# Router logits computed with the gate weights stationary in four column groups, then copied to SBUF and transposed back, with new hand-offs between TensorE, ScalarE and VectorE

A Trainium2 kernel in raw Bass, reviewed for correctness before it was run.

## The reference

~~~python
import numpy as np
import jax
import jax.numpy as jnp
def _softmax(x, axis=-1):
    return jax.nn.softmax(x, axis=axis)
def _gelu(x):
    return jax.nn.gelu(x, approximate=True)
def _silu(x):
    return jax.nn.silu(x)
def _sigmoid(x):
    return jax.nn.sigmoid(x)
def _layernorm(x, axis=-1, eps=1e-05):
    m = jnp.mean(x, axis=axis, keepdims=True)
    v = jnp.var(x, axis=axis, keepdims=True)
    return (x - m) / jnp.sqrt(v + eps)
def _scatter_add(tgt, idx, src, axis=0):
    return tgt.at[idx].add(src)
def _segment_sum(src, seg, n):
    return jax.ops.segment_sum(src, seg, n)
kernel_name = 'mk_seq_postln_d1_jaxref_r4_0c1eed'
def setup_inputs(seed: int=0):
    np.random.seed(seed)
    _w = jnp.asarray
    def _L0_attn_setup():
        import jax, jax.numpy as jnp
        import numpy as np
        B, T, D = (8, 1024, 256)
        LN_EPS = 1e-05
        def _diagonal_ssm_layer(x, Wd, bd, Wi, bi, gamma, beta):
            decays = jax.nn.sigmoid(jnp.einsum('btd,de->bte', x, Wd) + bd)
            inj = jnp.einsum('btd,de->bte', x, Wi) + bi
            def step(h, di):
                d, i = di
                h = d * h + i
                return (h, h)
            h0 = jnp.zeros((x.shape[0], x.shape[2]), dtype=x.dtype)
            _, states = jax.lax.scan(step, h0, (decays.transpose(1, 0, 2), inj.transpose(1, 0, 2)))
            states = states.transpose(1, 0, 2)
            mean = jnp.mean(states, axis=-1, keepdims=True)
            var = jnp.var(states, axis=-1, keepdims=True)
            normed = (states - mean) * jax.lax.rsqrt(var + LN_EPS) * gamma + beta
            return normed + x
        key = jax.random.key(seed)
        k0, k1, k2 = jax.random.split(key, 3)
        scale = 0.02
        x = jax.random.normal(k0, (B, T, D), dtype=jnp.float32)
        Wd = jax.random.normal(k1, (D, D), dtype=jnp.float32) * scale
        bd = jnp.full((D,), 1.4, dtype=jnp.float32)
        Wi = jax.random.normal(k2, (D, D), dtype=jnp.float32) * scale
        bi = jnp.zeros((D,), dtype=jnp.float32)
        gamma = jnp.ones((D,), dtype=jnp.float32)
        beta = jnp.zeros((D,), dtype=jnp.float32)
        return {'x': x, 'Wd': Wd, 'bd': bd, 'Wi': Wi, 'bi': bi, 'gamma': gamma, 'beta': beta}
    _L0_attn_in = _L0_attn_setup()
    def _L0_ffn_setup():
        import jax, jax.numpy as jnp
        import numpy as np
        E, K = (8, 4)
        B, S, D = (4, 256, 256)
        H = D * 2 * 4 // 3
        def _swiglu(u, w1, w2, w3):
            h = jnp.einsum('...d,hd->...h', u, w1)
            v = jnp.einsum('...d,hd->...h', u, w2)
            return jnp.einsum('...h,dh->...d', jax.nn.sigmoid(h) * h * v, w3)
        key = jax.random.key(seed)
        ks = jax.random.split(key, 9)
        std = 0.02
        return {'x': jax.random.normal(ks[0], (B, S, D), jnp.float32), 'Wg': jax.random.normal(ks[1], (E, D), jnp.float32) * std, 'routing_bias': jnp.zeros((E,), jnp.float32), 'W1': jax.random.normal(ks[2], (E, H, D), jnp.float32) * std, 'W2': jax.random.normal(ks[3], (E, H, D), jnp.float32) * std, 'W3': jax.random.normal(ks[4], (E, D, H), jnp.float32) * std, 'Ws1': jax.random.normal(ks[5], (H, D), jnp.float32) * std, 'Ws2': jax.random.normal(ks[6], (H, D), jnp.float32) * std, 'Ws3': jax.random.normal(ks[7], (D, H), jnp.float32) * std}
    _L0_ffn_in = _L0_ffn_setup()
    _d = {'L0_attn_x': _L0_attn_in['x'], 'L0_attn_Wd': _L0_attn_in['Wd'], 'L0_attn_bd': _L0_attn_in['bd'], 'L0_attn_Wi': _L0_attn_in['Wi'], 'L0_attn_bi': _L0_attn_in['bi'], 'L0_attn_gamma': _L0_attn_in['gamma'], 'L0_attn_beta': _L0_attn_in['beta'], 'L0_ffn_Wg': _L0_ffn_in['Wg'], 'L0_ffn_routing_bias': _L0_ffn_in['routing_bias'], 'L0_ffn_W1': _L0_ffn_in['W1'], 'L0_ffn_W2': _L0_ffn_in['W2'], 'L0_ffn_W3': _L0_ffn_in['W3'], 'L0_ffn_Ws1': _L0_ffn_in['Ws1'], 'L0_ffn_Ws2': _L0_ffn_in['Ws2'], 'L0_ffn_Ws3': _L0_ffn_in['Ws3']}
    _x0 = _d['L0_attn_x']
    _d['L0_attn_x'] = jax.random.normal(jax.random.fold_in(jax.random.key(seed), 1), (2, 2048, 256), dtype=_x0.dtype)
    del _x0
    return _d
def reference(L0_attn_x, L0_attn_Wd, L0_attn_bd, L0_attn_Wi, L0_attn_bi, L0_attn_gamma, L0_attn_beta, L0_ffn_Wg, L0_ffn_routing_bias, L0_ffn_W1, L0_ffn_W2, L0_ffn_W3, L0_ffn_Ws1, L0_ffn_Ws2, L0_ffn_Ws3):
    def _L0_attn_ref(x, Wd, bd, Wi, bi, gamma, beta):
        import jax, jax.numpy as jnp
        import numpy as np
        B, T, D = (8, 1024, 256)
        LN_EPS = 1e-05
        def _diagonal_ssm_layer(x, Wd, bd, Wi, bi, gamma, beta):
            decays = jax.nn.sigmoid(jnp.einsum('btd,de->bte', x, Wd) + bd)
            inj = jnp.einsum('btd,de->bte', x, Wi) + bi
            def step(h, di):
                d, i = di
                h = d * h + i
                return (h, h)
            h0 = jnp.zeros((x.shape[0], x.shape[2]), dtype=x.dtype)
            _, states = jax.lax.scan(step, h0, (decays.transpose(1, 0, 2), inj.transpose(1, 0, 2)))
            states = states.transpose(1, 0, 2)
            mean = jnp.mean(states, axis=-1, keepdims=True)
            var = jnp.var(states, axis=-1, keepdims=True)
            normed = (states - mean) * jax.lax.rsqrt(var + LN_EPS) * gamma + beta
            return normed + x
        return _diagonal_ssm_layer(x, Wd, bd, Wi, bi, gamma, beta)
    def _L0_ffn_ref(x, Wg, routing_bias, W1, W2, W3, Ws1, Ws2, Ws3):
        import jax, jax.numpy as jnp
        import numpy as np
        E, K = (8, 4)
        B, S, D = (4, 256, 256)
        H = D * 2 * 4 // 3
        def _swiglu(u, w1, w2, w3):
            h = jnp.einsum('...d,hd->...h', u, w1)
            v = jnp.einsum('...d,hd->...h', u, w2)
            return jnp.einsum('...h,dh->...d', jax.nn.sigmoid(h) * h * v, w3)
        gate = jnp.einsum('bsd,ed->bse', x, Wg) + routing_bias
        _, top_idx = jax.lax.top_k(gate, K)
        mask = jax.nn.one_hot(top_idx, E, dtype=gate.dtype).sum(-2)
        masked_gate = jnp.where(mask > 0, gate, -jnp.inf)
        probs = jax.nn.softmax(masked_gate, axis=-1)
        weights = probs * mask
        out = _swiglu(x, Ws1, Ws2, Ws3)
        h1 = jnp.einsum('bsd,ehd->ebsh', x, W1)
        h2 = jnp.einsum('bsd,ehd->ebsh', x, W2)
        eo = jnp.einsum('ebsh,edh->ebsd', jax.nn.sigmoid(h1) * h1 * h2, W3)
        out = out + jnp.einsum('ebsd,bse->bsd', eo, weights)
        return out
    x = L0_attn_x
    x = _layernorm(x + _L0_attn_ref(x, L0_attn_Wd, L0_attn_bd, L0_attn_Wi, L0_attn_bi, L0_attn_gamma, L0_attn_beta), axis=-1)
    x = _layernorm(x + _L0_ffn_ref(x, L0_ffn_Wg, L0_ffn_routing_bias, L0_ffn_W1, L0_ffn_W2, L0_ffn_W3, L0_ffn_Ws1, L0_ffn_Ws2, L0_ffn_Ws3), axis=-1)
    return x
_drawn_inputs = setup_inputs
def setup_inputs(seed=0):
    import zlib
    import numpy as np
    out = dict(_drawn_inputs(seed))
    spreads = {'L0_attn_bd': (1.399999976158142, 0.2),
     'L0_attn_bi': (0.0, 0.1),
     'L0_attn_gamma': (1.0, 0.2),
     'L0_attn_beta': (0.0, 0.1),
     'L0_ffn_routing_bias': (0.0, 0.8)}
    factors = {'L0_ffn_Wg': 5.618,
     'L0_ffn_W1': 4.065,
     'L0_ffn_W2': 3.999,
     'L0_ffn_W3': 4.004,
     'L0_ffn_Ws1': 3.615,
     'L0_ffn_Ws2': 3.563,
     'L0_ffn_Ws3': 3.561}
    for name, (base, spread) in spreads.items():
        noise = np.random.default_rng([zlib.crc32(name.encode()), seed]).standard_normal(out[name].shape)
        drawn = base * np.exp(spread * noise) if base else spread * noise
        out[name] = jnp.asarray(drawn.astype(out[name].dtype))
    for name, factor in factors.items():
        out[name] = (out[name] * factor).astype(out[name].dtype)
    return out
~~~

## The kernel before

This version passed the check below.

Parts that the change does not touch are left out, as marked.

~~~python
from contextlib import ExitStack
import numpy as np
import concourse.bass as bass
from concourse import mybir
P = 128
ALU = mybir.AluOpType
ACT = mybir.ActivationFunctionType
F32 = mybir.dt.float32
F16 = mybir.dt.float16
U32 = mybir.dt.uint32
AX_X = mybir.AxisListType.X
I32 = mybir.dt.int32
LN_EPS = 1e-5
TT = 512
JT = TT // P
TB = 256
JB = TB // P
TL = 384
JL = TL // P
XS = 16.0
WS = 64.0
def dims(H, D):
# ... lines 23 to 33 left out
def build(nc, xT, x_tok, small, wpack, out):
    E1 = wpack.shape[0]
    E = E1 - 1
    K = 4
    N, D = x_tok.shape
    B = 2
    H = 682
    FC, REM, KD = dims(H, D)
    NC = FC + 1
    NT = N // P
    NSTEP = N // TT
    AHEAD = 2
    EARLY = NSTEP - AHEAD
    NS = N // TB
    S1 = 9
    SA = S1 * JB // JL
    assert SA * JL == S1 * JB
    S2 = NS - S1
    NR = (K * N // P + 2 * E) // JB
    MW = KD * (2 * FC + 1) * P
    DW = NC * D
    HVS = 4
    SLOTS = 3
    GS = 3
    FLIGHT = 3
    FIELD_BITS = 7
    FIELD = 1 << FIELD_BITS
    R2 = 64
    Q = 32
    QV = REM - Q
    MIXED = [(0, Q + 2 * QV), (R2, R2 + Q)]
    BIG = 32768.0
    GW = E + K
    CHOSEN = 3.0e38
    PAST = -3.0e38
    EARLY_TILES = NT - JT
    EARLY_CHOSEN = 8
    OG, OB, OR, OC, OGW = 0, D, 2 * D, 2 * D + E, 2 * D + E + 4
    OW = OGW + KD * E
    SM = OW + 2 * KD * D
    NG = K * N // P + 2 * E
    LOADS = 16 * (JL + 1)
    TAIL_BANK = 3
# ... lines 77 to 79 left out
    OWN = [[], [0, 1], [2], [3], [4], [5], [6]]
    EXTRA = [0, 2, 2, 3, 2, 0, 0]
    assert OWN[-1]
    assert len(EXTRA) == S2 and sum(EXTRA) == S1 and sorted(sum(OWN, [])) == list(range(S2))
    RW = D + E
    xs = nc.dram_tensor("rows_by_place", [NG * P, RW], F32, kind="Internal").ap()
    xs_values = xs[:, 0:D].bitcast(F16)
    ctx = ExitStack()
    with ctx:
        def sb(name, shape, dt):
            return ctx.enter_context(nc.sbuf_tensor(name, shape, dt))
        def sem(name):
            return ctx.enter_context(nc.semaphore(name))
        sm = sb("sm", [P, SM], F32)
        ident = sb("ident", [P, P], F32)
        tri = sb("tri", [P, P], F16)
        ones = sb("ones", [P, P], F16)
# ... lines 97 to 99 left out
        y_rows = sb("y_rows", [P, NT, RW], F32)
        y_values = y_rows[:, :, 0:D].bitcast(F16)
        y_hl = y_values.rearrange("p n (s d) -> p n s d", s=2)
        y_weights = y_rows[:, :, D:RW]
        work = sb("work", [P, 13, KD * TT], F32)
        def kt(n):
            return work[:, n, :].rearrange("p (k t) -> p k t", k=KD)
        def jd(n):
            return work[:, n, :].rearrange("p (j d) -> p j d", j=JT)
        xt, dec, inj, st, u, zr = ([v(2 * n + b) for b in range(B)]
                                   for n, v in enumerate((kt, kt, kt, kt, jd, jd)))
        yT = kt(12)
        SETW = (MW + DW) // (KD * TT) + 1
        assert 2 * SETW <= 10
        neg_half = sb("neg_half", [P, 2 * JT], F32)
        low_row = sb("low_row", [P, 1], F32)
        low_sign = sb("low_sign", [P, 1], F32)
        start_state = sb("start_state", [P, 1], F32)
        half_beta = sb("half_beta", [P, D], F32)
        stat1 = [sb(f"stat1{b}", [P, JT, 3], F32) for b in range(B)]
        stat2 = [sb(f"stat2{b}", [P, JT, 3], F32) for b in range(B)]
        ve = sb("ve", [P, JT], F32)
        rs1 = [sb(f"rs1{b}", [P, JT], F32) for b in range(B)]
        rs2 = [sb(f"rs2{b}", [P, JT], F32) for b in range(B)]
        nm2 = sb("nm2", [P, JT], F32)
        nb2 = [sb(f"nb2{b}", [P, JT], F32) for b in range(B)]
        gate_room = sb("gate_room", [P, NT, GW], F32)
        gate = gate_room[:, :, 0:E]
        chosen = sb("chosen", [P, NT, GW], F32)
        top = sb("top", [P, NT, 8], F32)
        best = sb("best", [P, NT, 8], F32)
        ex = sb("ex", [P, NT, E], F32)
        es = sb("es", [P, NT], F32)
        iota_r = sb("iota_r", [P, JB], F32)
        mask_h = sb("mask_h", [P, NT, E], F16)
        seg = sb("seg", [P, E, NT], F32)
        tot, inc = (work[:, 11, n * NT * E:(n + 1) * NT * E].rearrange("p (e t) -> p e t", e=E) for n in range(2))
        key = work[:, 11, 2 * NT * E:3 * NT * E].rearrange("p (t e) -> p t e", e=E)
        place = sb("place", [P, K, NT], U32)
        one8 = sb("one8", [P, E], F32)
        cnt = sb("cnt", [P, 8, E], F32)
        cnt_i = sb("cnt_i", [P, 3, E], I32)
        pair_n = sb("pair_n", [P, E // 2], F32)
        blocks = sb("blocks", [P, E], I32)
        pairs = sb("pairs", [P, E // 2], I32)
        pad = sb("pad", [P, E, JB], F32)
        past_limit = sb("past_limit", [P, E, JB], F32)
        pad_at = sb("pad_at", [P, E, JB], U32)
        stage = sb("stage", [P, MW + DW], F32)
        wshared = sb("wshared", [P, 2 * (MW + DW)], F16)
        def weight_set(flat):
            return (flat[:, 0:2 * MW].rearrange("p (s n) -> p s n", s=2),
                    flat[:, 2 * MW:2 * (MW + DW)].rearrange("p (s n) -> p s n", s=2))
# ... lines 153 to 155 left out
        SH = 2
        xb = ([sb(f"xb{n}", [P, 2 * KD, TB], F16) for n in range(2)]
              + [sb(f"xb_odd{n}", [P, 2 * KD, TB], F16) for n in range(2)]
              + [sb(f"xb_tail{n}", [P, 2 * KD, TL], F16) for n in range(2)])
        sil = sb("sil", [P, SLOTS, TL], F32)
        g32 = sb("g32", [P, SLOTS, TL], F32)
        g_hi = sb("g_hi", [P, NC, TL], F16)
        g_lo = sb("g_lo", [P, FC, TL], F16)
        eb = sb("eb", [P, JL, D], F32)
        row_weights = ([sb(f"row_weights{n}", [P, JB, E], F32) for n in range(2)]
# ... lines 166 to 169 left out
        psA = ctx.enter_context(nc.psum_tensor("psA", [P, 4, 512], F32))
        psB = ctx.enter_context(nc.psum_tensor("psB", [P, 2, 512], F32))
        psC = ctx.enter_context(nc.psum_tensor("psC", [P, 2, 512], F32))
# ... lines 173 to 181 left out
        bases_written = sem("bases_written")
        consts_ready = sem("consts_ready")
        pool_steps = sem("pool_steps")
        convert_steps = sem("convert_steps")
        products_ready = sem("products_ready")
        products_read = sem("products_read")
        table_loaded = sem("table_loaded")
        dve_steps = sem("dve_steps")
        u_filled = [sem(f"u_filled{b}") for b in range(B)]
        residual_ready = sem("residual_ready")
        half_beta_ready = sem("half_beta_ready")
        shared_high_ready = sem("shared_high_ready")
        shared_low_ready = sem("shared_low_ready")
        states_ready = sem("states_ready")
        states_turned = sem("states_turned")
        states_read = sem("states_read")
        moments1_ready = sem("moments1_ready")
        moments2_ready = sem("moments2_ready")
        rstd1_ready = sem("rstd1_ready")
        rstd2_ready = sem("rstd2_ready")
        first_normed = sem("first_normed")
        y_ready = sem("y_ready")
        y_high_ready = sem("y_high_ready")
        y_low_ready = sem("y_low_ready")
        yT_ready = sem("yT_ready")
        yT_turned = sem("yT_turned")
        logits_summed = sem("logits_summed")
        logits_ready = sem("logits_ready")
        shifted_ready = sem("shifted_ready")
        exps_ready = sem("exps_ready")
        early_steps = sem("early_steps")
        route_steps = sem("route_steps")
        mask_ready = sem("mask_ready")
        ranks_ready = sem("ranks_ready")
        blocks_ready = sem("blocks_ready")
        places_ready = sem("places_ready")
        pad_places_ready = sem("pad_places_ready")
        payload_ready = sem("payload_ready")
        scattered = [[sem(f"scattered{k}_{i}") for i in range(FLIGHT if k == 0 else 2)] for k in range(K)]
        pads_written = [sem(f"pads_written{e}") for e in range(E)]
        weight_set_ready = sem("weight_set_ready")
        first_high_ready = sem("first_high_ready")
        first_low_ready = sem("first_low_ready")
        rows_marked = sem("rows_marked")
        sets_free = sem("sets_free")
        xb_loaded = sem("xb_loaded")
        spare_filled = sem("spare_filled")
        up_ready = sem("up_ready")
        silu_ready = sem("silu_ready")
        gated_ready = sem("gated_ready")
        gated_high_ready = sem("gated_high_ready")
        high_doubled = sem("high_doubled")
        gated_low_ready = sem("gated_low_ready")
# ... lines 235 to 257 left out
        def gated_rows(g, c, r, end, T):
            if isinstance(g, int) and g < 2 or c % SLOTS == 0:
                return g32[r:end, c % SLOTS, 0:T]
            return psC[r:end, c % SLOTS - 1, 0:T]
        block = ctx.enter_context(nc.Block())
        gamma = sm[:, OG:OG + D]
# ... lines 264 to 266 left out
        bi = sm[:, OC + 2:OC + 4]
        wg = sm[:, OGW:OGW + KD * E]
        HALF = 2 * KD * P
        wdi = sm[:, OW:SM].rearrange("p (m w k e) -> p m w k e", m=KD, w=2, k=KD)
        NCONST = 13
        WARM = 10
        BRIDGE = 6
        steps = range(NSTEP)
        MP = MW // 4
        pieces = [(a * MP, MP) for a in range(4)] + [(MW, DW // 2), (MW + DW // 2, DW // 2)]
        UP_PIECES = 4
# ... lines 278 to 281 left out
        LOW_ORDER = [*range(0, NSTEP, B), *range(1, NSTEP, B)]
# ... lines 283 to 302 left out
        def pair_rows(eng, p):
# ... lines 304 to 309 left out
            return [(eng.snap(n[0] >> 1), eng.snap(n[0] & 1), first, None),
                    (eng.snap(n[1] >> 1), eng.snap(n[1] & 1), eng.snap(first + ((n[0] + 1) >> 1)), None)]
        def early_slot(i):
            return 4 + (SA - i) % 2
        def late_slot(i):
            return (i - S1) % 2
        def expert_blocks(eng, w, row, run):
# ... lines 317 to 326 left out
            with eng.If(odd > 0):
                run(TL, eng.snap(first + full), None if group is None else eng.snap(group + JB * full), 4 + w)
        def blocks_until(eng, e):
            full, odd, first, _ = expert_row(eng, e)
            return eng.snap(eng.snap(first + full) + odd)
        FINISH = [[S1 + q for q in OWN[i]] + list(range(sum(EXTRA[:i]), sum(EXTRA[:i + 1]))) for i in range(S2)]
        LOTS = [i for i in range(S2) if FINISH[i]]
        POOL_LOT = len(LOTS) - 2
        ORDER = []
# ... lines 336 to 346 left out
        def _(sp):
# ... lines 348 to 371 left out
            def load_ahead(i):
                sp.wait_ge(y_low_ready, max(low_rank(step_of(n)) for n in range(JL * i, JL * (i + 1))))
                load_shared(i, JL * i, JL, early_slot(i))
            def load_turned(s):
                if s >= B:
# ... lines 377 to 394 left out
            for s in steps:
                if B <= s + 1 < NSTEP:
                    fill_residual(s + 1)
                if s + AHEAD + 1 < NSTEP:
                    load_turned(s + AHEAD + 1)
                if s == 1:
# ... lines 401 to 406 left out
            def load_rows(T, b, group, slot):
                room_for(SA + b)
                J = T // P
# ... lines 410 to 430 left out
        def _(pool):
            pool.memset(zeros[:, :], 0.0).then_inc(consts_ready, 1)
            pool.memset(ones[:, :], 1.0).then_inc(consts_ready, 1)
            pool.memset(ident[:, :], 0.0).then_inc(bases_written, 1)
            pool.memset(tri[:, :], 1.0).then_inc(bases_written, 1)
            pool.memset(seg[:, :, :], 1.0).then_inc(bases_written, 1)
            pool.wait_ge(bases_written, 3)
            pool.affine_select(out=ident[:, :], in_=ident[:, :], compare_op=ALU.not_equal, fill=1.0, base=0,
                               pattern=[[-1, P]], channel_multiplier=1).then_inc(consts_ready, 1)
            pool.affine_select(out=tri[:, :], in_=tri[:, :], compare_op=ALU.is_gt, fill=0.0, base=0,
# ... lines 441 to 509 left out
            for s in steps:
                rstd1(s)
                if B <= s + 1 < NSTEP:
                    add_x(s + 1)
                rstd2(s)
# ... lines 515 to 531 left out
            def convert(n, w):
                t = conversion(n)
                for i in range(2 * len(pieces)):
                    convert_step(t, n, w, i)
            pool.wait_ge(products_ready, 4 * NSTEP)
            pool.wait_ge(states_turned, 2 * NSTEP)
            pool.wait_ge(first_normed, NSTEP)
            pool.sem_inc(sets_free, 1)
            pool.wait_ge(rows_marked, 8)
# ... lines 541 to 645 left out
        def _(act):
# ... lines 647 to 650 left out
            act.wait_ge(small_loaded, 16)
            def acts(s, ms=range(KD)):
                b = s % B
                if s >= B:
                    act.wait_ge(states_ready, 2 * (s - B) + 2)
                for m in ms:
                    act.wait_ge(products_ready, 4 * s + 2 * m + 1)
                    act.activation(dec[b][:, m, :], psA[:, 2 * m, :], ACT.Sigmoid, bias=bd[:, m:m + 1])\
                        .then_inc(products_read, 1)
                    act.wait_ge(products_ready, 4 * s + 2 * m + 2)
                    act.activation(inj[b][:, m, :], psA[:, 2 * m + 1, :], ACT.Identity, bias=bi[:, m:m + 1])\
                        .then_inc(products_read, 1)
            def normed(s):
                b = s % B
                g0 = tok(s) // P
                act.wait_ge(rstd2_ready, s + 1)
                for j in range(JT):
                    last = act.activation(y[:, g0 + j, :], zr[b][:, j, :], ACT.Identity,
                                          scale=rs2[b][:, j:j + 1], bias=nb2[b][:, j:j + 1])
                last.then_inc(y_ready, 1)
                act.wait_ge(y_ready, s + 1)
                act.activation(y_hl[:, g0:g0 + JT, 0, :], y[:, g0:g0 + JT, :], ACT.Copy, scale=XS)\
                    .then_inc(y_high_ready, 1)
            def turned(s):
                act.wait_ge(yT_turned, s + 1)
                act.activation(yT, psC[:, :, :], ACT.Copy).then_inc(yT_ready, 1)
            def shared_high(i):
                a, m = pieces[i]
                if i == 0:
                    act.wait_ge(weights_loaded, 16)
                act.activation(parts_of(SH, a, m)[0], stage[:, a:a + m], ACT.Copy, scale=WS)\
                    .then_inc(shared_high_ready, 1)
            for s in range(AHEAD):
                acts(s)
            for s in steps:
                if s:
                    normed(s - 1)
                if s + AHEAD < NSTEP:
                    acts(s + AHEAD, [0])
                if s:
                    turned(s - 1)
                if s + AHEAD < NSTEP:
                    acts(s + AHEAD, [1])
                if s < len(pieces):
                    shared_high(s)
            def last_rows():
                normed(NSTEP - 1)
                turned(NSTEP - 1)
            def ffn_block(g, T=TB, ahead=None, beside=None):
                def silu(c):
                    act.wait_ge(up_ready, NC * g + c + 1)
                    act.wait_ge(gated_ready, NC * g + c + 1 - SLOTS + HVS)
                    n = P if c < FC else R2
                    r0 = 0 if c < FC else R2
                    act.activation(sil[r0:r0 + n, c % SLOTS, 0:T], psA[0:n, chunk_bank(c, T), 0:T], ACT.Silu,
                                   scale=1.0 / (XS * WS)).then_inc(silu_ready, 1)
                def high(c):
                    act.wait_ge(gated_ready, NC * g + c + 1 + HVS)
                    n = P if c < FC else R2
                    act.activation(g_hi[0:n, c, 0:T], gated_rows(g, c, 0, n, T), ACT.Copy).then_inc(gated_high_ready, 1)
                    if c == FC:
                        act.wait_ge(gated_high_ready, NC * g + c + 1)
                        act.activation(g_hi[R2 + Q:P, c, 0:T], g_hi[0:Q, c, 0:T], ACT.Copy).then_inc(high_doubled, 1)
                first = 2 if ahead else 1
                for c in range(first):
                    silu(c)
                if ahead:
                    ahead()
                for c in range(first, NC):
                    if beside:
                        beside(c - 1)
                    if ahead:
                        high(c - first)
                        silu(c)
                    else:
# ... lines 726 to 729 left out
            def expert_rows(e, T, b, group, slot):
# ... lines 731 to 734 left out
                J = T // P
                for j in range(J):
                    last = act.activation(eb[:, j, :], down_sum(j), ACT.Copy,
                                          scale=row_weights[slot][:, j, e:e + 1])
                last.then_inc(down_read, 1)
                act.wait_ge(down_read, b + SA + 2)
                r0 = nc.s_assert_within(act.snap(group * P), 0, (NG - J) * P)
                act.dma_start(xs[bass.ds(r0, T), 0:D].rearrange("(j p) d -> p j d", p=P), eb[:, 0:J, :])\
                    .then_inc(rows_stored, 16)
            def first_high(i):
                a, m = pieces[i]
                if i == 0:
                    act.wait_ge(weights_loaded, 32)
                    act.wait_ge(states_ready, 2 * NSTEP)
                act.activation(parts_of(0, a, m)[0], stage[:, a:a + m], ACT.Copy, scale=WS)\
                    .then_inc(first_high_ready, 1)
            ffn_block(0, TL, ahead=last_rows)
            ffn_block(1, TL)
            act.wait_ge(shifted_ready, 1)
            act.activation(ex[:, :, :], ex[:, :, :], ACT.Exp).then_inc(exps_ready, 1)
# ... lines 755 to 765 left out
            for g in range(2, SA):
                ffn_block(g, TL, beside=first_high_beside(g))
            act.wait_ge(blocks_ready, 1)
            for e in range(E):
# ... lines 770 to 773 left out
            BESIDE = 3
# ... lines 775 to 811 left out
        def _(pe):
            def products(s, ms=range(KD)):
# ... lines 814 to 816 left out
                for m in ms:
                    if s == 0:
                        pe.wait_ge(wdi_loaded[m], 16)
                    if s == 0 and m == 0:
# ... lines 821 to 824 left out
                        for w in range(2):
                            for k in range(1, KD):
                                last = pe.matmul(psA[:, w, :], wdi[:, 0, w, k, :], xt[0][:, k, :],
                                                 start=False, stop=(k == KD - 1))
                            last.then_inc(products_ready, 1)
                        continue
                    for w in range(2):
# ... lines 832 to 834 left out
                        for k in range(KD):
                            last = pe.matmul(psA[:, q, :], wdi[:, m, w, k, :], xt[b][:, k, :],
                                             start=(k == 0), stop=(k == KD - 1))
                        last.then_inc(products_ready, 1)
            def states(s):
                b = s % B
                pe.wait_ge(states_ready, 2 * s + 2)
                for h in range(2):
                    if s:
                        pe.wait_ge(states_read, 2 * (s - 1) + h + 1)
                    for j in range(2):
                        for m in range(KD):
                            t0 = (2 * h + j) * P
                            last = pe.transpose(psB[:, h, j * D + m * P:j * D + (m + 1) * P],
                                                st[b][:, m, t0:t0 + P], ident[:, :])
                    last.then_inc(states_turned, 1)
            def y_turned(s):
                g0 = tok(s) // P
                if s:
                    pe.wait_ge(logits_ready, s)
                if s >= EARLY - 1:
                    for _ in range(BRIDGE):
                        pe.matmul(psC[:, 0, :], ones[:, :], zeros[:, 0:D].bitcast(F16), start=True, stop=True)
                pe.wait_ge(y_ready, s + 1)
                for k in range(KD):
                    for j in range(JT):
                        last = pe.transpose(psC[:, k, j * P:(j + 1) * P], y[:, g0 + j, k * P:(k + 1) * P], ident[:, :])
                last.then_inc(yT_turned, 1)
            def gates(s):
                pe.wait_ge(yT_ready, s + 1)
                for j in range(JT):
                    for k in range(KD):
                        last = pe.matmul(psC[:, 0, j * E:(j + 1) * E], yT[:, k, j * P:(j + 1) * P],
                                         wg[:, k * E:(k + 1) * E], start=(k == 0), stop=(k == KD - 1))
                last.then_inc(logits_summed, 1)
            def ranks():
                pe.wait_ge(mask_ready, 1)
                m = mask_h[:, :, :].rearrange("p t e -> p (t e)")
                pe.matmul(psC[:, 1, 0:NT * E], tri[:, :], m, start=True, stop=True)
                pe.matmul(psC[:, 1, NT * E:2 * NT * E], ones[:, :], m, start=True, stop=True).then_inc(ranks_ready, 1)
            def up(w, g, chunks, T=TB, slot=0, beside=None):
                W = wa[w][:, :, :].rearrange("p s (k c n) -> p s k c n", k=KD, n=P)
                def side(dst, ci):
                    for k in range(KD):
                        for n, (ws, xs_) in enumerate([(0, 0), (0, 1), (1, 0)]):
                            last = pe.matmul(dst, W[:, ws, k, ci, :], xb[slot][:, KD * xs_ + k, 0:T],
                                             start=(k == 0 and n == 0), stop=(k == KD - 1 and n == 2))
                    return last
                pe.wait_ge(xb_loaded, LOADS * g + LOADS)
                for c in chunks:
                    if T <= TB:
                        before = c - 4 if c >= 4 else (c + 4 if c + 4 < NC else c) - NC
                    else:
                        before = c - 2 if c >= 2 else (-1 if c == 0 else TAIL_BANK - NC)
                    pe.wait_ge(gated_ready, NC * g + before + 1 + HVS)
                    if c == (TAIL_BANK if T <= TB else TAIL_BANK // 2):
                        pe.wait_ge(down_read, g + 1)
                    last = side(psA[:, chunk_bank(c, T), 0:T], 2 * c)
                    if c < FC:
                        last = side(second_product(c, T), 2 * c + 1)
                    last.then_inc(up_ready, 1)
                    if beside:
                        beside(c)
            def down(w, g, T=TB):
                W3 = w3[w][:, :, :].rearrange("p s (c d) -> p s c d", d=D)
                for c in range(NC):
# ... lines 901 to 903 left out
                    for j in range(T // P):
# ... lines 905 to 909 left out
                        else:
                            last = pe.matmul(o, g_hi[:, c, j * P:(j + 1) * P], W3[:, 1, c, :], start=False, stop=True)
                last.then_inc(down_ready, 1)
            def ffn_block(w, g, T=TB, slot=0, between=None, beside=None):
                up(w, g, range(NC), T, slot, beside)
                if between:
                    between()
# ... lines 917 to 951 left out
            def expert_turns(w, beside):
# ... lines 953 to 960 left out
                with pe.If_ne(odd_of[w][pe.engine], 0):
                    past = pe.snap(past_of[w], donate=True, min_val=SA, max_val=SA + NR)
                    ffn_block(w, past, TL, 4 + w, beside=beside)
            pe.wait_ge(consts_ready, 2)
            for _ in range(WARM):
                pe.matmul(psC[:, 0, :], ones[:, :], zeros[:, 0:D].bitcast(F16), start=True, stop=True)
            products(0)
            products(1, [0])
            pe.wait_ge(small_loaded, 16)
            pe.wait_ge(consts_ready, NCONST)
            states(0)
            products(1, [1])
            for s in steps:
                if s == EARLY:
                    pe.wait_ge(products_read, 4 * NSTEP)
                if s + AHEAD < NSTEP:
                    products(s + AHEAD, [0])
                if s:
                    y_turned(s - 1)
                if s + AHEAD < NSTEP:
                    products(s + AHEAD, [1])
                if s == EARLY:
                    pe.wait_ge(shared_low_ready, UP_PIECES)
                if s >= EARLY:
                    up(SH, 0, [s - EARLY], TL, early_slot(0))
                if s:
                    gates(s - 1)
                if s + 1 < NSTEP:
                    states(s + 1)
            y_turned(NSTEP - 1)
            up(SH, 0, [2], TL, early_slot(0))
            gates(NSTEP - 1)
            up(SH, 0, [3, 4, 5], TL, early_slot(0))
            pe.wait_ge(states_read, 2 * NSTEP)
            pe.wait_ge(shared_low_ready, len(pieces) + len(MIXED))
            down(SH, 0, TL)
            pe.wait_ge(logits_ready, NSTEP)
            ffn_block(SH, 1, TL, early_slot(1), between=ranks)
            def read_sizes(c):
                if c == 0:
                    pe.wait_ge(blocks_ready, 1)
                    for regs in (first_of[1], past_of[1], odd_of[1]):
                        nc.regs_mov(regs, SA)
                if c < E // 2:
                    load_pair(c)
                if c > 0:
                    read_first(pair_words[0], c - 1)
            assert E // 2 <= NC
            for g in range(2, SA):
                ffn_block(SH, g, TL, early_slot(g), beside=read_sizes if g == SA - 1 else None)
            pe.wait_ge(first_low_ready, len(pieces) + len(MIXED))
            pe.sem_inc(weight_set_ready, 1)
            with pe.Fori(0, E // 2) as p:
                counted(pe, weight_set_ready, 2 * p + 1)
                expert_turns(0, lambda c: read_second(pair_words[0], c))
                counted(pe, weight_set_ready, 2 * p + 2)
                expert_turns(1, lambda c: read_first(pair_words[1], c))
                for p0 in range(E // 2 - 1):
                    nc.regs_mov(pair_words[p0], pe.snap(pair_words[p0 + 1], min_val=1, max_val=(NT + 1) * FIELD ** 2 - 1))
            nc.regs_alu(late_of, past_of[1], odd_of[1], ALU.add)
            late = pe.snap(late_of, donate=True, min_val=SA, max_val=SA + NR)
            for i in range(S1, NS):
                ffn_block(SH, late + (i - S1), slot=late_slot(i))
        @block.vector
        def _(dve):
# ... lines 1026 to 1047 left out
            def first_norm(s):
# ... lines 1049 to 1059 left out
                for j in range(JT):
                    ins = dve.scalar_tensor_tensor(zr[b][:, j, :], psB[:, j // 2, (j % 2) * D:(j % 2 + 1) * D],
                                                   stat1[b][:, j, 1:2], gamma, ALU.subtract, ALU.mult)
                    if j % 2:
                        ins.then_inc(states_read, 1)
                if s + 1 < NSTEP:
                    scan(s + 1, 1)
                dve.wait_ge(states_read, 2 * s + 2)
# ... lines 1068 to 1080 left out
            def low_rows(s):
                g0 = tok(s) // P
                dve.wait_ge(y_high_ready, s + 1)
                dve.scalar_tensor_tensor(y_hl[:, g0:g0 + JT, 1, :], y[:, g0:g0 + JT, :], XS,
                                         y_hl[:, g0:g0 + JT, 0, :], ALU.mult, ALU.subtract).then_inc(y_low_ready, 1)
            def low_half(s, h):
                g0 = tok(s) // P + JB * h
                dve.wait_ge(y_high_ready, s + 1)
                ins = dve.scalar_tensor_tensor(y_hl[:, g0:g0 + JB, 1, :], y[:, g0:g0 + JB, :], XS,
                                               y_hl[:, g0:g0 + JB, 0, :], ALU.mult, ALU.subtract)
                if h:
                    ins.then_inc(y_low_ready, 1)
            def shared_low(i):
                a, m = pieces[i]
                hi, lo = parts_of(SH, a, m)
                dve.wait_ge(shared_high_ready, i + 1)
                full = whole(a, m)
                dve.scalar_tensor_tensor(lo, stage[:, a:a + m], WS, hi, ALU.mult, ALU.subtract)\
                    .then_inc(shared_low_ready, 1)
                if full < m:
                    dve.wait_ge(shared_low_ready, i + 1)
                    for r, end in MIXED:
                        dve.tensor_copy(lo[r:end, full:m], hi[r:end, full:m]).then_inc(shared_low_ready, 1)
            def logits(s):
                g0 = tok(s) // P
                dve.wait_ge(logits_summed, s + 1)
                dve.tensor_tensor(gate[:, g0:g0 + JT, :], psC[:, 0, 0:JT * E].rearrange("p (t e) -> p t e", e=E),
                                  rb.unsqueeze(1).to_broadcast([P, JT, E]), ALU.add).then_inc(logits_ready, 1)
            ngroup, turns, nblock, upto, b_upto, start, limit, tail = (cnt[:, n, :] for n in range(8))
            flat = "p e t -> p (e t)"
            def largest(lo, hi):
                for n in range(lo, hi):
                    ins = dve.max(top[:, n, :], gate[:, n, :])
                t.add(ins)
                t.wait()
                t.add(dve.tensor_copy(best[:, lo:hi, 0:K], top[:, lo:hi, 0:K]))
                t.wait()
            def choose(lo, hi):
                for n in range(lo, hi):
                    ins = dve.match_replace(chosen[:, n, :], best[:, n, :], gate_room[:, n, :], CHOSEN)
                t.add(ins)
            def chosen_early():
                dve.wait_ge(logits_ready, NSTEP - 1)
                largest(0, EARLY_TILES)
                choose(0, EARLY_CHOSEN)
            def chosen_late():
                dve.wait_ge(logits_ready, NSTEP)
                largest(EARLY_TILES, NT)
                choose(EARLY_CHOSEN, NT)
                t.wait()
                dve.tensor_single_scalar(mask_h[:, :, :], chosen[:, :, 0:E], CHOSEN, ALU.is_equal)\
                    .then_inc(mask_ready, 1)
            def shift():
                dve.tensor_tensor(ex[:, :, :], gate[:, :, :], top[:, :, 0:1].to_broadcast([P, NT, E]), ALU.subtract)\
                    .then_inc(shifted_ready, 1)
            def weigh():
# ... lines 1137 to 1146 left out
            def count():
                dve.wait_ge(mask_ready, 1)
                dve.wait_ge(ranks_ready, 1)
                t.add(dve.tensor_copy(tot[:, :, :], psC[:, 1, NT * E:2 * NT * E].rearrange("p (t e) -> p e t", e=E)))
                t.wait()
                t.add(dve.tensor_tensor_scan(inc[:, :, :].rearrange(flat), seg[:, :, :].rearrange(flat),
# ... lines 1153 to 1190 left out
            def place_keys():
# ... lines 1192 to 1194 left out
                t.add(dve.tensor_tensor(key[:, :, :], inc[:, :, :].rearrange("p e t -> p t e"),
                                        psC[:, 1, 0:NT * E].rearrange("p (t e) -> p t e", e=E), ALU.subtract))
                t.wait()
                t.add(dve.scalar_tensor_tensor(key[:, :, :], key[:, :, :], BIG, mask_h[:, :, :], ALU.add, ALU.mult))
# ... lines 1199 to 1232 left out
            def ffn_block(g, T=TB, beside=None):
# ... lines 1234 to 1240 left out
                def low(c):
# ... lines 1242 to 1246 left out
                    for dst, r, end in rows:
                        last = dve.tensor_tensor(dst, gated_rows(g, c, r, end, T), g_hi[r:end, c, 0:T], ALU.subtract)
                    last.then_inc(gated_low_ready, 1)
                for c in range(NC):
                    gated(c)
# ... lines 1252 to 1266 left out
            for s in steps:
                first_norm(s)
                if s - 1 in (0, 2):
                    low_rows(s - 1)
                if s + 2 < NSTEP:
                    scan(s + 2, 0)
                if 1 <= s <= len(pieces):
                    shared_low(s - 1)
            logits(NSTEP - 2)
            early = Tally(dve, early_steps)
            late = Tally(dve, route_steps)
# ... lines 1278 to 1316 left out
            def ahead_tiles(g):
                return range(JL * g, JL * (g + 1))
            ffn_block(0, TL, beside=routed_beside(0))
            logits(NSTEP - 1)
            t.wait()
            t = late
            chosen_late()
            add_shared(0, ahead_tiles(0))
            ffn_block(1, TL, beside=routed_beside(1))
            count()
            place_keys()
            add_shared(1, ahead_tiles(1))
            for g in range(2, SA):
                ffn_block(g, TL, beside=routed_beside(g))
                add_shared(g, ahead_tiles(g))
            dve.wait_ge(blocks_ready, 1)
# ... lines 1333 to 1393 left out
def pack(a):
    x = np.asarray(a["L0_attn_x"])
    B, T, D = x.shape
# ... lines 1397 to 1412 left out
    FC, REM, KD = dims(H, D)
    up = np.zeros((E1, P, KD, 2 * FC + 1, P), W1.dtype)
    for n, w in enumerate((W1, W2)):
        wt = w.transpose(0, 2, 1).reshape(E1, KD, P, H).transpose(0, 2, 1, 3)
        up[:, :, :, n:2 * FC:2, :] = wt[..., :FC * P].reshape(E1, P, KD, FC, P)
        up[:, :, :, 2 * FC, n * 64:n * 64 + 32] = wt[..., FC * P:FC * P + 32]
        for r in range(32, 32 + 3 * (REM - 32), REM - 32):
            up[:, :, :, 2 * FC, n * 64 + r:n * 64 + r + REM - 32] = wt[..., FC * P + 32:]
    down = np.zeros((E1, P, FC + 1, D), W3.dtype)
    w3t = W3.transpose(0, 2, 1)
# ... lines 1423 to 1425 left out
    for r in range(32, 32 + 3 * (REM - 32), REM - 32):
        down[:, r:r + REM - 32, FC] = w3t[:, FC * P + 32:]
    wpack = np.concatenate([up.reshape(E1, P, -1), down.reshape(E1, P, -1)], axis=2)
    return {"xT": xT, "x_tok": x_tok, "small": np.ascontiguousarray(small), "wpack": np.ascontiguousarray(wpack)}
def kernel(**inputs):
# ... lines 1431 to 1434 left out
    args = [nc.dram_tensor(n, v.shape, mybir.dt.from_np(v.dtype), kind="ExternalInput").ap()
            for n, v in arrays.items()]
    out = nc.dram_tensor("out", arrays["x_tok"].shape, F32, kind="ExternalOutput").ap()
# ... lines 1438 to 1441 left out
~~~

## The change

The router product makes the eight gate columns the stationary operand and streams 128 tokens at a time. The four token groups of a step land in the four 32-partition quadrants of one PSUM bank and can run side by side in the array. ScalarE copies the resulting rows to SBUF, and one TensorE transpose puts tokens back on partitions in the other bank. VectorE then adds the routing bias as before. The transpose is issued after other TensorE work so that the copy is hidden.

~~~diff
--- before.py
+++ after.py
@@ -122,8 +122,9 @@
         rs1 = [sb(f"rs1{b}", [P, JT], F32) for b in range(B)]
         rs2 = [sb(f"rs2{b}", [P, JT], F32) for b in range(B)]
         nm2 = sb("nm2", [P, JT], F32)
         nb2 = [sb(f"nb2{b}", [P, JT], F32) for b in range(B)]
+        logit_rows = sb("logit_rows", [P, P], F32)
         gate_room = sb("gate_room", [P, NT, GW], F32)
         gate = gate_room[:, :, 0:E]
         chosen = sb("chosen", [P, NT, GW], F32)
         top = sb("top", [P, NT, 8], F32)
@@ -204,8 +205,10 @@
         y_high_ready = sem("y_high_ready")
         y_low_ready = sem("y_low_ready")
         yT_ready = sem("yT_ready")
         yT_turned = sem("yT_turned")
+        logits_in_rows = sem("logits_in_rows")
+        logits_copied = sem("logits_copied")
         logits_summed = sem("logits_summed")
         logits_ready = sem("logits_ready")
         shifted_ready = sem("shifted_ready")
         exps_ready = sem("exps_ready")
@@ -673,8 +676,13 @@
                     .then_inc(y_high_ready, 1)
             def turned(s):
                 act.wait_ge(yT_turned, s + 1)
                 act.activation(yT, psC[:, :, :], ACT.Copy).then_inc(yT_ready, 1)
+            def copy_logits(s):
+                act.wait_ge(logits_in_rows, s + 1)
+                if s:
+                    act.wait_ge(logits_summed, s)
+                act.activation(logit_rows[:, :], psC[:, 0, 0:P], ACT.Copy).then_inc(logits_copied, 1)
             def shared_high(i):
                 a, m = pieces[i]
                 if i == 0:
                     act.wait_ge(weights_loaded, 16)
@@ -690,13 +698,16 @@
                 if s:
                     turned(s - 1)
                 if s + AHEAD < NSTEP:
                     acts(s + AHEAD, [1])
+                if s:
+                    copy_logits(s - 1)
                 if s < len(pieces):
                     shared_high(s)
             def last_rows():
                 normed(NSTEP - 1)
                 turned(NSTEP - 1)
+                copy_logits(NSTEP - 1)
             def ffn_block(g, T=TB, ahead=None, beside=None):
                 def silu(c):
                     act.wait_ge(up_ready, NC * g + c + 1)
                     act.wait_ge(gated_ready, NC * g + c + 1 - SLOTS + HVS)
@@ -861,13 +872,16 @@
                         last = pe.transpose(psC[:, k, j * P:(j + 1) * P], y[:, g0 + j, k * P:(k + 1) * P], ident[:, :])
                 last.then_inc(yT_turned, 1)
             def gates(s):
                 pe.wait_ge(yT_ready, s + 1)
-                for j in range(JT):
-                    for k in range(KD):
-                        last = pe.matmul(psC[:, 0, j * E:(j + 1) * E], yT[:, k, j * P:(j + 1) * P],
-                                         wg[:, k * E:(k + 1) * E], start=(k == 0), stop=(k == KD - 1))
-                last.then_inc(logits_summed, 1)
+                for k in range(KD):
+                    for j in range(JT):
+                        last = pe.matmul(psC[Q * j:Q * j + E, 0, 0:P], wg[:, k * E:(k + 1) * E],
+                                         yT[:, k, j * P:(j + 1) * P], start=(k == 0), stop=(k == KD - 1))
+                last.then_inc(logits_in_rows, 1)
+            def logits_turned(s):
+                pe.wait_ge(logits_copied, s + 1)
+                pe.transpose(psC[:, 1, 0:P], logit_rows[:, :], ident[:, :]).then_inc(logits_summed, 1)
             def ranks():
                 pe.wait_ge(mask_ready, 1)
                 m = mask_h[:, :, :].rearrange("p t e -> p (t e)")
                 pe.matmul(psC[:, 1, 0:NT * E], tri[:, :], m, start=True, stop=True)
@@ -986,12 +1000,16 @@
                 if s:
                     gates(s - 1)
                 if s + 1 < NSTEP:
                     states(s + 1)
+                if s:
+                    logits_turned(s - 1)
             y_turned(NSTEP - 1)
             up(SH, 0, [2], TL, early_slot(0))
             gates(NSTEP - 1)
-            up(SH, 0, [3, 4, 5], TL, early_slot(0))
+            up(SH, 0, [3], TL, early_slot(0))
+            logits_turned(NSTEP - 1)
+            up(SH, 0, [4, 5], TL, early_slot(0))
             pe.wait_ge(states_read, 2 * NSTEP)
             pe.wait_ge(shared_low_ready, len(pieces) + len(MIXED))
             down(SH, 0, TL)
             pe.wait_ge(logits_ready, NSTEP)
@@ -1103,9 +1121,10 @@
                         dve.tensor_copy(lo[r:end, full:m], hi[r:end, full:m]).then_inc(shared_low_ready, 1)
             def logits(s):
                 g0 = tok(s) // P
                 dve.wait_ge(logits_summed, s + 1)
-                dve.tensor_tensor(gate[:, g0:g0 + JT, :], psC[:, 0, 0:JT * E].rearrange("p (t e) -> p t e", e=E),
+                dve.tensor_tensor(gate[:, g0:g0 + JT, :],
+                                  psC[:, 1, 0:P].rearrange("p (t q) -> p t q", q=Q)[:, :, 0:E],
                                   rb.unsqueeze(1).to_broadcast([P, JT, E]), ALU.add).then_inc(logits_ready, 1)
             ngroup, turns, nblock, upto, b_upto, start, limit, tail = (cnt[:, n, :] for n in range(8))
             flat = "p e t -> p (e t)"
             def largest(lo, hi):
~~~

## The check

The check is the build for the chip, then a run in the instruction-level simulator with its race detector on. The run must end, and the outputs must be finite and agree with the reference within bounds. The ways it can end:

A. it passes
B. a data race: two accesses to the same memory (SBUF, PSUM or DRAM) that nothing orders, a PSUM bank conflict among them
C. a semaphore race: a wait that different increments can meet, or an increment or clear that is not ordered with a wait and can change what the wait sees
D. deadlock or hang: instructions wait on each other for ever, whether the build finds the cycle, the simulator stops, or the run times out
E. NaN or inf turns up in an output or on the way
F. wrong values: finite, but they differ from the reference by more than the check allows
G. a read of memory that was never written or still holds another tile's data, or an access out of bounds
H. the build refuses the kernel: no space, an operand or instruction that the hardware rules do not allow, or a check of the builder such as low-precision accumulation
I. the chip stops the program with an error

## The review, before the run

**Layout.** `wg[:, k * E:(k + 1) * E]` is [128, 8] and `yT[:, k, j * P:(j + 1) * P]` is [128, 128], so the product is [8, 128], matching `psC[Q * j:Q * j + E, 0, 0:P]`. After the transpose, column 32j+e of partition t holds expert e of token 128j+t. The view `"p (t q) -> p t q", q=Q` with `[:, :, 0:E]` gives [128, 4, 8]. That is what `gate[:, g0:g0 + JT, :]` expects.

**Accumulation.** With k outside j, four groups are open in one bank at once. Their outputs start at partitions 0, 32, 64 and 96, with 8 rows each. The Trainium skill's PSUM page limits a start to the bank and the quadrants written, so the second start does not clear the first group's bits. The k=1 matmul then adds.

**Rows no gate matmul writes.** `copy_logits` reads all 128 partitions, but each quadrant receives only 8 rows. `y_turned(s)` filled both banks on every partition just before, so the other 96 rows hold finite y values. They become transposed columns 8..31 of each 32, which are never read. No NaN enters the transpose.

**psC bank 0.** The ACT read waits for `logits_in_rows`, which is on the last of eight in-order matmuls. The next PE write, including the BRIDGE matmuls, is in `y_turned(s+1)` behind `pe.wait_ge(logits_ready, s)`. That follows `logits_summed`, which follows `logits_copied`. Between gates and copy the PE writes only psB (`states`) or psA (`up`). `gated_rows` uses psC only from g=2.

**psC bank 1.** ACT's `turned` read finishes before gates, through `yT_ready`. The transpose is read by `logits` after `logits_summed`. The next writer is either `y_turned` behind `logits_ready`, or `ranks` behind `mask_ready`.

**SBUF.** ACT writes `logit_rows` and PE reads it behind `logits_copied, s + 1`. The overwrite waits on `logits_summed, s`. `yT` is rewritten only after `copy_logits` has waited for the gates that read it.

**Counts.** With NSTEP=8, each of the four semaphores on this path (`logits_in_rows`, `logits_copied`, `logits_summed`, `logits_ready`) gets one increment per step. Each is waited at s+1 or s, and the last value is 8.

**Deadlock, loop.** In PE trip s the order is `y_turned(s-1)`, gates, `states(s+1)`, `logits_turned(s-1)`. ACT runs `copy_logits(s-1)` after `acts(s+2,[1])`, whose products precede gates on PE. The VectorE loop leaves step 6 until after the loop, so trip s presumably handles step s-2. That needs the PE transpose at the end of trip s-1. It also needs `states(s)`, fed by the scans and state reads of VectorE trip s-1 or earlier. No cycle appears, although the call itself is among the omitted lines.

**Deadlock, tail.** ACT issues silu(0) and silu(1) before `last_rows`. `copy_logits(7)` needs gates(7), which follows `up` chunk 2, which needs gated(0), which needs only silu(0). `up` chunk 3 needs gated(1), from silu(1). The transpose comes next, and chunks 4 and 5 need later silus that ACT issues once the copy ends. This is closed.

**Numerics.** Operands stay fp32 with the same two-term order over k. The copy is an fp32 Copy, and the transpose is the fp32 form already used for y. Top-k choices should not move.

**Least trust: `psC[Q * j:Q * j + E, 0, 0:P]` at j=3.** No visible matmul in the older code wrote PSUM from a non-zero start partition. The new calls pass no explicit tile position. The skill's TensorE page takes the column tile from the output's start partition and lists 0/32/64/96, so 96 with 8 rows is legal there. A stricter builder check on the start partition, or a per-bank check on open groups, would refuse it.

**Space.** `logit_rows` adds 512 bytes per partition. Adding the visible tensors and assuming a 32 KiB `y` gives about 204 KiB of roughly 208 KiB. It probably fits, but several allocations are not shown.

Chances: A 67, B 4, C 2, D 5, E 1, F 5, G 2, H 13, I 1.

Forecast: A

## The result

The version passed the check. It also gave the right result on a Trainium2 chip.

## Why

The version builds, passes the simulator with its race detector, and gave the right result on the chip. The slips named below were not run.

**Four open groups in one bank.** `for k in range(KD):` now stands outside `for j in range(JT):`, so all four groups of a step are open at once. This is sound because the outputs moved to `psC[Q * j:Q * j + E, 0, 0:P]`, with Q = 32, so they start at partitions 0, 32, 64 and 96. The Trainium skill's PSUM page says a starting matmul clears the written-bits of its bank only on the quadrants it writes.

The old output, `psC[:, 0, j * E:(j + 1) * E]`, put all groups on the same partitions. With the new loop order there, the start of j = 1 would have cleared the bits of j = 0. The k = 1 product of j = 0 would then have overwritten its k = 0 half. The new loop order depends on the new layout.

**Unwritten rows.** `copy_logits` reads 128 partitions, of which the gate products write 32. In `y_turned`, the transposes into `psC[:, k, j * P:(j + 1) * P]` fill both banks on all partitions beforehand, for every step. The other 96 rows hold old finite values. They come out in columns 8 to 31 of each 32, which `[:, :, 0:E]` drops. The warm-up products into `psC[:, 0, :]` had also written every partition of bank 0 before that. Without any such fill, the copy would read memory that was never written.

**Bank 0.** ACT reads it after `act.wait_ge(logits_in_rows, s + 1)`. For steps 0 to 6 the next overwrite in the lines shown, bridge products included, stands in the next `y_turned` after `pe.wait_ge(logits_ready, s)`. That wait is unchanged, but now also covers ACT: `logits_ready` follows `logits_summed`, which follows `logits_copied`.

**Bank 1.** ACT's `turned` read ends before `gates`, because `gates` waits on `yT_ready`. The transpose comes later on the PE. VectorE reads it after `logits_summed`. The next writers, `y_turned` and `ranks`, both come after `logits_ready`.

**`logit_rows`.** One buffer serves all eight steps. `act.wait_ge(logits_summed, s)` keeps the copy of step s behind the transpose of step s-1. The chain through `logits_ready` and the next `gates` implies the same order, so this wait makes it explicit.

**Order in the loop.** In PE trip s, `states(s + 1)` comes before `logits_turned(s - 1)`. `states(s + 1)` needs `scan(s + 1, 1)`, which VectorE issues inside `first_norm(s)`. Had VectorE called `logits(s - 1)` ahead of that scan, PE would have waited in `states` for the scan, and VectorE would have waited in `logits` for a transpose that PE issues later. The in-loop call is in lines left out. The run, which ended, shows that it is placed safely.

**Order in the tail.** PE issues chunk 2, `gates(NSTEP - 1)`, chunk 3, the transpose, then chunks 4 and 5. ACT issues silu of chunks 0 and 1, then `last_rows`, then silu of chunk 2. Of the gated chunks, chunks 2 and 3 wait for 0 and 1 alone. Chunk 4 needs gated chunk 2, whose silu stands after `copy_logits(NSTEP - 1)` on ACT, and that copy needs `gates`. Moving `gates` behind chunk 4 would have closed a cycle.

**Numerics.** The two products over k are still added in fp32 in the same order, and the copy and transpose stay fp32.

**Not settled.** The evidence does not show whether the four column groups overlap in time, whether the change is faster, or which single wait is indispensable.

## On a chip

The chip gives no error when one group clears another's bits, while two engines that meet in one bank and quadrant raise one. The run on a Trainium2 chip gave the right result, so neither fault showed for this version and these inputs. This rests on the PSUM page named above and on the reported result.

## The review in hindsight

The forecast was right. The deciding step was "the second start does not clear the first group's bits", which tied the swapped loops to the four quadrants. Two others followed: the stale rows traced to columns "which are never read", and the tail worked through chunk by chunk.

The review gave H 13 for a start partition of 96 and for space. The build accepted both.

One step was firmer than its evidence: "the PE writes only psB (`states`) or psA (`up`)". The destination `second_product(c, T)` is defined in lines left out, so the statement about `up` was an assumption and should have been marked as one, as the review did for the in-loop `logits` call. The run showed no fault there.

## What to carry to other kernels

When accumulation loops are swapped so that several groups, each beginning with its own `start`, are open at once, check that each group has its own PSUM bank or its own 32-partition quadrant. When a copy reads more partitions than the products write, find the earlier write that fills the rest, and check that the extra values are finite and are dropped later. When a new stage is put between a product and its reader, follow each old wait through the longer chain, then place the new instruction in every engine's order and look for a wait on something issued later.
